# A change to a kernel

A Trainium2 kernel in raw Bass. Each change is traced through the code before it is run; then its result is given, and at the end why.

## The inputs

From the reference program:

~~~python
kernel_name = 'mk_prb_d1_jaxref_r4_ea2a1b'
~~~

The reference program's inputs, by name, type and shape:

~~~text
L0_attn_u: float32 [1, 2048, 1024]
L0_attn_Lambda_ri: float32 [64, 2]
L0_attn_p_ri: float32 [64, 2]
L0_attn_q_ri: float32 [64, 2]
L0_attn_Vc_ri: float32 [64, 64, 2]
L0_attn_Ct_ri: float32 [1, 64, 2]
L0_attn_Bp: float32 [64, 1]
L0_attn_D: float32 [1]
L0_attn_log_step: float32 [1]
L0_ffn_gate_Wq: int32 [2752, 512]
L0_ffn_up_Wq: int32 [2752, 512]
L0_ffn_down_Wq: int32 [1024, 1376]
L0_ffn_gate_scale: float32 [2752, 16]
L0_ffn_gate_zero: float32 [2752, 16]
L0_ffn_up_scale: float32 [2752, 16]
L0_ffn_up_zero: float32 [2752, 16]
L0_ffn_down_scale: float32 [1024, 43]
L0_ffn_down_zero: float32 [1024, 43]
~~~

## The kernel

This version passes the check below. Parts that the changes do not touch are left out, as marked.

~~~python
import numpy as np
import concourse.bass as bass
from concourse import mybir
from contextlib import ExitStack
S, H, I, NS = 2048, 1024, 2752, 64
P = 128
SB = 512
GROUP = 64
NG = 10
NT = 21
TAIL = 96
TB = 64
KH = 4
KC = 11
NU = 44
L = H
M8 = L // P
EPS = 1e-5
XS_LOG = 8
XS, WS, HS = 2.0 ** XS_LOG, 2.0 ** 10, 2.0 ** -2
A11, A12, S2, S1, S3, S4, A22 = range(7)
# ... lines 22 to 27 stand in the diff
W_POS = {j: i for i, j in enumerate(W_ORDER)}
D_POS = {j: i for i, j in enumerate(D_ORDER)}
LAST_POS = {j: i for i, j in enumerate(LAST_ORDER)}
T_ORDER = (T1, T3, T2, T4)
T_POS = {j: i for i, j in enumerate(T_ORDER)}
E_ORDER = (A11, S3)
L_ORDER = (A12, A22, S1, S2, S4)
E_POS = {j: i for i, j in enumerate(E_ORDER)}
L_POS = {j: i for i, j in enumerate(L_ORDER)}
H_PLACE = {A11: (0, 0), S3: (0, 0), S2: (0, 0), S1: (0, 1), A12: (1, 0), S4: (1, 0), A22: (1, 1)}
W_PLACE = {B11: (0, 0), T1: (0, 0), B21: (0, 1), T4: (0, 1), T3: (1, 0), B22: (1, 1), T2: (1, 1)}
def unit(t, p):
    if t < 2:
        return 2 * p + t
    if t == 20:
        return 43 if p else 40
    if t == 21:
        return 41 + p
    return 4 * (t // 2) + 2 * (t % 2) + p
def products_before(n):
    return 7 * n if n <= 41 else 7 * 41 + 2 * (n - 41) + (5 if n > 43 else 0)
def full(n):
    return n if n <= 40 else 41
def full_before(n):
    return n - 1 if n <= 40 else 40
PHASE_A = products_before(NU)
# ... lines 54 to 79 left out
def s4_plus_int4_swiglu(nc, x_d, raw_gate, raw_up, raw_v, raw_down, raw_tail,
# ... lines 81 to 86 left out
    with ctx:
        def sem(name):
            return ctx.enter_context(nc.semaphore(name))
        BASE, END = 1152, 229344
        ctx.enter_context(nc.sbuf_tensor("arena", [P, (END - BASE) // 4 - 8], f32))
        size = {f32: 4, i32: 4, f16: 2}
        def at(name, shape, dt, place):
            n = size[dt]
            for d in shape[1:]:
                n *= d
            assert place % 32 == 0 and place + n <= END - BASE, (name, place, n)
            return nc.alloc_sbuf_tensor_at(name, shape, dt, offset=BASE + place)
        K1 = 1024
        W0 = 0
        X0 = W0 + 60 * K1
        H0 = X0 + 112 * K1
        S0 = H0 + 42 * K1
        wf = at("wf", [P, 2, 2, 2, 512], f32, W0)
        raw = at("raw", [P, 2, 512], i32, W0 + 16 * K1)
        sz = at("sz", [P, 2, 2, 512], f32, W0 + 20 * K1)
        ds = at("ds", [P, 2, 2, 512], f16, W0 + 28 * K1)
# ... lines 108 to 114 stand in the diff
        g1 = at("g1", [P, SB], f32, H0 + 8 * K1)
        sil = at("sil", [P, SB], f32, H0 + 10 * K1)
        hf = [at(f"hf{p}", [P, 2, 2, SB], f32, H0 + (12 + 8 * p) * K1) for p in range(2)]
        hs = at("hs", [P, 7, 4, 2, P], f16, H0 + 28 * K1)
        x_first = [at(f"xa{q}", [P, 2, H], f32, X0 + (56 + 8 * q) * K1) for q in range(4)]
        sum_first = [at(f"xs{q}", [P, 4, SB], f32, X0 + (88 + 8 * q) * K1) for q in range(3)]
        x_second = [at(f"xb{q}", [P, 2, H], f32, H0 + (20 + 8 * q) * K1) for q in range(2)]
        sum_second = [at(f"xt{i}", [P, SB], f32, (H0 + (36 + 2 * i) * K1, W0 + 28 * K1)[i == 3]) for i in range(4)]
        w_place = [X0, X0 + 22 * K1, X0 + 56 * K1, X0 + 78 * K1, W0, W0 + 22 * K1, H0 + 20 * K1]
        wd = [at(f"wd{j}", [P, KC, 2, SB], f16, w_place[j]) for j in range(7)]
        h_place = [X0 + 44 * K1, X0 + 44 * K1 + 5632, X0 + 100 * K1, X0 + 100 * K1 + 5632]
        hr = [at(f"hr{i}", [P, KC, 2, P], f16, h_place[i]) for i in range(4)]
        acc = [at(f"acc{s}", [P, 2, H], f32, H0 + 8 * K1 * s) for s in range(2)]
        xc = [at(f"xc{i}", [P, 2, 2, KH, P], f16, W0 + (44 + 4 * i) * K1) for i in range(2)]
        us = [at(f"us{i}", [P, 2, KH, P], f16, W0 + (52 + 2 * i) * K1) for i in range(2)]
        ctmp = at("ctmp", [P, SB], f32, W0 + 56 * K1)
        kshift = at("kshift", [P, 2, SB], f32, W0 + 52 * K1)
        strip = [at(f"strip{i}", [P, 2, SB], f16, (H0 + 16 * K1, H0 + 18 * K1, W0 + 58 * K1)[i]) for i in range(3)]
        flip = at("flip", [P, P], f32, X0 + 55 * K1)
        place = [S0]
        def small(name, shape, dt=f32):
# ... lines 136 to 138 left out
            t = at(name, shape, dt, place[0])
# ... lines 140 to 167 left out
        px = [ctx.enter_context(nc.psum_tensor(f"px{i}", [P, SB], f32)) for i in range(2)]
        py = [ctx.enter_context(nc.psum_tensor(f"py{i}", [P, SB], f32)) for i in range(2)]
        pz = [ctx.enter_context(nc.psum_tensor(f"pz{i}", [P, SB], f32)) for i in range(2)]
        pv = [ctx.enter_context(nc.psum_tensor(f"pv{i}", [P, SB], f32)) for i in range(2)]
        banks = (px, py, pz)
        kpad = nc.dram_tensor("kpad", [2, P + L // 2], f32, kind="Internal").ap()
        h_d = nc.dram_tensor("h_d", [8, 7, P, KC, 2 * P], f16, kind="Internal").ap()
        w_d = nc.dram_tensor("w_d", [7, P, KC, 2 * SB], f16, kind="Internal").ap()
        xc_d = nc.dram_tensor("xc_d", [2, 2, P, 2, 2, KH, SB], f16, kind="Internal").ap()
        x_in = [sem(f"x_in{i}") for i in range(6)]
        slab_in = [sem(f"slab_in{i}") for i in range(2)]
        ident_in, par_in, tab_in, angle_in, xc_out = (sem(n) for n in ("ident_in", "par_in", "tab_in", "angle_in", "xc_out"))
        stat_done, rstd_done, xn_done, xsum_done, xt_done, xhi_done, xlo_done = \
# ... lines 181 to 188 stand in the diff
        hs_out = [sem(f"hs_out{j}") for j in range(7)]
        dve_order, pool_order, wzero_done = sem("dve_order"), sem("pool_order"), sem("wzero_done")
        step_done, cauchy_done, s4_read, dft_done, kzero_done, kt_done, krow_done = \
            (sem(n) for n in ("step_done", "cauchy_done", "s4_read", "dft_done", "kzero_done", "kt_done", "krow_done"))
        resolvent_done, roots_done, kcol_done, kabs_done, kscale_done = \
            (sem(n) for n in ("resolvent_done", "roots_done", "kcol_done", "kabs_done", "kscale_done"))
        kpad_out, kshift_in, flip_in, flip_done, strip_hi, strip_done = \
            (sem(n) for n in ("kpad_out", "kshift_in", "flip_in", "flip_done", "strip_hi", "strip_done"))
        wd_in = [sem(f"wd_in{j}") for j in range(7)]
        hr_in = [sem(f"hr_in{i}") for i in range(4)]
        acc_in = [sem(f"acc_in{s}") for s in range(2)]
        xc_in = [sem(f"xc_in{i}") for i in range(2)]
        out_done = [sem(f"out_done{s}") for s in range(2)]
        down_done, acc_done, conv_done, conv_added, u_hi, u_done, a_hi, a_done, csum_done = \
            (sem(n) for n in ("down_done", "acc_done", "conv_done", "conv_added", "u_hi", "u_done", "a_hi", "a_done", "csum_done"))
# ... lines 204 to 206 left out
        def w_dest(t, j, part):
            return wo[t % 2][:, j, part, :].rearrange("p (a w) -> p a w", a=2)
# ... lines 209 to 219 left out
        def x_dest(q, j, part):
            return xo[q // 4][:, j, part, :, (q % 4) * P:(q % 4 + 1) * P]
        def head_bank(n):
            return (pv[0], pv[1], px[1], py[1], pz[1])[n % 5] if n < 28 else pv[n % 2]
# ... lines 224 to 242 left out
        def _(sp):
# ... lines 244 to 290 left out
            def store_xc(p, blk, kh, j):
                sp.dma_start(xc_d[p, blk, :, kh, :, :, :].rearrange("p a k s -> p (a k s)"),
                             xo[p][:, j, :, :, :].rearrange("p a k s -> p (a k s)")).then_inc(xc_out, 16)
# ... lines 294 to 308 left out
            for h2 in range(2):
                for i, src in enumerate((lam_d, p_d, q_d, ct_d)):
# ... lines 311 to 334 left out
            for g in range(1, NG):
# ... lines 336 to 345 left out
                if g > 1:
                    store_w(g - 2, T4)
# ... lines 348 to 355 left out
                if g > 1:
                    store_w(g - 2, T2)
# ... lines 358 to 391 left out
            store_w(NG - 2, T4)
# ... lines 393 to 398 left out
            store_w(NG - 2, T2)
# ... lines 400 to 409 left out
            store_w(NG, T2)
            def load_wd(j, k0, k1):
                if k0 == 0:
                    q = split_place(NG - 2, j)
                    sp.wait_ge(ds_out[split_slot(q)], 16 * (SPLIT_TURN[q] + 1))
                if k1 == KC:
                    for g in (NG - 1, NG):
                        q = split_place(g, j)
                        sp.wait_ge(ds_out[split_slot(q)], 16 * (SPLIT_TURN[q] + 1))
                sp.dma_start(wd[j][:, k0:k1, :, :].rearrange("p k a w -> p (k a w)"),
                             w_d[j, :, k0:k1, :].rearrange("p k w -> p (k w)")).then_inc(wd_in[j], 16)
# ... lines 421 to 454 left out
            sp.wait_ge(prod_done, products_before(42))
# ... lines 456 to 462 left out
            load_wd(0, KC - 2, KC)
            store_w(NG, T4)
# ... lines 465 to 468 left out
            load_wd(1, KC - 2, KC)
            for j in (T2, T3, T4):
                store_w(NG - 1, j)
            sp.wait_ge(prod_done, PHASE_A)
            load_hr(0, 1, 0)
            load_hr(0, 1, 1)
            sp.wait_ge(hf_done, 88)
# ... lines 476 to 481 left out
            for n in range(2):
                sp.dma_start(kshift[:, n, :], bass.AP(kpad.tensor, n * (P + L // 2) + 1, [[1, P], [1, SB]]))\
                    .then_inc(kshift_in, 16)
            load_wd(2, KC - 2, KC)
# ... lines 486 to 490 left out
            load_wd(3, 0, KC)
            load_hr(0, 3, 0)
            load_hr(0, 3, 1)
            load_wd(4, 0, KC)
# ... lines 495 to 497 left out
            load_wd(5, 0, KC)
# ... lines 499 to 505 left out
            load_wd(6, 0, KC)
# ... lines 507 to 531 left out
        def _(pool):
# ... lines 533 to 543 left out
            def x_sums(q):
# ... lines 545 to 550 left out
                a11, a12, a21, a22 = (x[:, h, c * SB:(c + 1) * SB] for h in range(2) for c in range(2))
                o1, o3, o2, o4 = (x_sum(q, i) for i in range(4))
                pool.tensor_tensor(o1, a21, a22, ALU.add).then_inc(xsum_done, 1)
# ... lines 554 to 578 left out
            def c22(n):
                pool.wait_ge(snap_done, 4 * full(n) + 4)
                pool.tensor_tensor(u3[:, :], u3[:, :], s5[:, :], ALU.add).then_inc(u2_done, 1)
# ... lines 582 to 597 left out
            w_low(0, T2)
            x_sums(3)
            w_low(0, T4)
# ... lines 601 to 613 left out
            w_low(1, T2)
            w_low(1, T4)
# ... lines 616 to 628 left out
            for j in (T2, T4):
# ... lines 630 to 633 left out
            for g in range(1, NG):
# ... lines 635 to 644 left out
                if g > 1:
                    d_low(g - 2, T4)
# ... lines 647 to 655 left out
                w_low(2 * g + 1, T2)
                w_low(2 * g + 1, T4)
                if g > 1:
                    d_low(g - 2, T2)
# ... lines 660 to 674 left out
                w_low(2 * g + 2, T2)
                w_low(2 * g + 2, T4)
# ... lines 677 to 693 left out
            d_low(NG - 2, T4)
# ... lines 695 to 699 left out
            d_low(NG - 2, T2)
# ... lines 701 to 709 left out
            d_low(NG, T2)
# ... lines 711 to 716 left out
            d_low(NG, T4)
# ... lines 718 to 722 left out
            d_low(NG - 1, T2)
            d_low(NG - 1, T3)
            d_low(NG - 1, T4)
# ... lines 726 to 728 left out
        def _(act):
            act.dma_start(ident[:, :], ident_d).then_inc(ident_in, 16)
            def normalize(q):
                act.wait_ge(rstd_done, q + 1)
                x = x_tiles(q)
                for h in range(2):
                    c = 2 * q + h
                    act.activation(x[:, h, :], x[:, h, :], ACT.Identity, scale=rstd[:, c:c + 1],
                                   bias=nmr[:, c:c + 1]).then_inc(xn_done, 1)
            def x_high(q, j):
                n = 7 * q + j
                act.wait_ge(xt_done, n + 1)
                act.activation(x_dest(q, j, 0), head_bank(n)[:, :].rearrange("p (k s) -> p k s", k=KH),
                               ACT.Copy).then_inc(xhi_done, 1)
            def w_high(t, j):
                if j in T_POS:
                    act.wait_ge(wsum_done, 4 * t + T_POS[j] + 1)
# ... lines 746 to 759 stand in the diff
                if j in T_POS:
                    act.wait_ge(dsum_done, sum_place(g, j) + 1)
                else:
                    half_, kh = W_PLACE[j]
                    act.wait_ge(deq_done, down_slab(g, kh, half_) + 1)
                    if g == NG and kh == 1:
                        act.wait_ge(wzero_done, 1)
                if SPLIT_TURN[q]:
                    act.wait_ge(ds_out[split_slot(q)], 16 * SPLIT_TURN[q])
                act.activation(d_dest(q)[:, 0, :], d_place_of(g, j), ACT.Copy).then_inc(dhi_done, 1)
            def h_high(g, p, j):
                n = unit(2 * g + H_PLACE[j][0], p)
                if j == S3:
                    act.wait_ge(hs3_done, 2 * g + p + 1)
                elif j in (S1, S2, S4):
                    act.wait_ge(hsum_done, 3 * (2 * g + p) + (S1, S2, S4).index(j) + 1)
                else:
                    act.wait_ge(hf_done, 2 * n + H_PLACE[j][1] + 1)
                    if g == NG and j in (A12, A22):
                        act.wait_ge(hzero_done, p + 1)
                if g + p > 0:
                    act.wait_ge(hs_out[j], 16 * (2 * g + p))
# ... lines 782 to 809 stand in the diff
                    act.wait_ge(hf_done, 2 * n)
                act.activation(sil[:, :], px[n % 2][:, :], ACT.Silu, scale=1.0 / (XS * WS)).then_inc(sil_done, 1)
            def load_wd(j):
                q = split_place(NG - 2, j)
                act.wait_ge(ds_out[split_slot(q)], 16 * (SPLIT_TURN[q] + 1))
                act.dma_start(wd[j][:, 0:KC - 2, :, :].rearrange("p k a w -> p (k a w)"),
                              w_d[j, :, 0:KC - 2, :].rearrange("p k w -> p (k w)")).then_inc(wd_in[j], 16)
            def silu_tail(n):
                act.wait_ge(prod_done, products_before(n) + 1)
                act.wait_ge(hf_done, 2 * n)
                act.activation(g1[P - TB:P, :], px[n % 2][0:TB, :], ACT.Silu, scale=1.0 / (XS * WS)).then_inc(sil_done, 1)
                act.wait_ge(prod_done, products_before(n) + 2)
                act.activation(sil[P - TB:P, :], py[n % 2][0:TB, :], ACT.Silu, scale=1.0 / (XS * WS)).then_inc(sil_done, 1)
            normalize(0)
            normalize(1)
            w_high(0, B11)
            w_high(0, B21)
# ... lines 827 to 829 left out
            w_high(0, B22)
            w_high(0, T1)
            w_high(0, T3)
# ... lines 833 to 835 left out
            w_high(0, T2)
            w_high(0, T4)
            for j in range(7):
                x_high(2, j)
            for j in range(7):
                x_high(3, j)
            normalize(4)
            snap_s1(0)
            w_high(1, B11)
            w_high(1, B21)
# ... lines 846 to 855 stand in the diff
            x_high(4, 6)
            silu_first(0)
            w_high(1, B22)
            w_high(1, T1)
            w_high(1, T3)
            for j in range(0, 2):
                x_high(5, j)
            w_high(1, T2)
            w_high(1, T4)
            for j in range(2, 4):
                x_high(5, j)
            silu_second(0)
            normalize(6)
            for j in range(4, 7):
                x_high(5, j)
            snap_s1(1)
# ... lines 872 to 881 stand in the diff
            silu_first(1)
            for j in range(7):
                x_high(7, j)
            silu_second(1)
            h_high(0, 0, A11)
# ... lines 887 to 896 stand in the diff
            h_high(0, 0, S4)
            silu_second(2)
            w_high(2, B11)
# ... lines 900 to 909 stand in the diff
            silu_first(3)
            w_high(2, T2)
            w_high(2, T4)
            for g in range(1, NG):
                n = 4 * g
                silu_second(n - 1)
                if g > 1:
                    h_high(g - 1, 0, S2)
                    h_high(g - 1, 0, S4)
                snap_s1(n)
                h_high(g - 1, 1, A12)
# ... lines 921 to 930 stand in the diff
                snap_u3(n)
                w_high(2 * g + 1, B22)
                h_high(g - 1, 1, S1)
                w_high(2 * g + 1, T1)
                silu_second(n)
                w_high(2 * g + 1, T3)
                snap_s1(n + 1)
                h_high(g - 1, 1, S2)
# ... lines 939 to 947 stand in the diff
                    d_high(g - 2, T2)
                snap_u3(n + 1)
                h_high(g - 1, 1, S4)
                d_high(g - 1, B11)
                h_high(g, 0, S3)
                silu_second(n + 1)
# ... lines 954 to 963 stand in the diff
                h_high(g, 1, S3)
                w_high(2 * g + 2, T1)
                silu_second(n + 2)
                h_high(g, 0, A12)
                w_high(2 * g + 2, T3)
# ... lines 969 to 977 stand in the diff
                h_high(g, 0, S1)
            silu_second(39)
            h_high(NG - 1, 0, S2)
            h_high(NG - 1, 0, S4)
            snap_s1(40)
# ... lines 983 to 992 stand in the diff
            d_high(NG - 2, T4)
            h_high(NG - 1, 1, S1)
            silu_second(40)
            h_high(NG - 1, 1, S2)
            d_high(NG - 2, T3)
            h_high(NG, 0, A11)
            d_high(NG - 2, T2)
# ... lines 1000 to 1002 left out
            load_wd(0)
# ... lines 1004 to 1009 left out
            d_high(NG, T2)
            silu_tail(42)
            load_wd(1)
            d_high(NG - 1, B11)
            h_high(NG, 0, S1)
            h_high(NG, 0, S2)
            snap_s1(43)
# ... lines 1017 to 1028 stand in the diff
            d_high(NG - 1, T1)
            silu_second(43)
            d_high(NG - 1, T2)
            d_high(NG - 1, T3)
            d_high(NG - 1, T4)
            for j in (A11, S3, S1, S2, S4):
                h_high(NG, 1, j)
            act.wait_ge(kscale_done, 1)
            scale = ksc[:, 0:1].bitcast(f32)
            act.wait_ge(flip_done, 1)
            act.activation(strip[0][:, 0, :], pv[0][:, :], ACT.Copy, scale=scale).then_inc(strip_hi, 1)
            act.wait_ge(flip_done, 2)
            act.activation(strip[1][:, 0, :], pv[1][:, :], ACT.Copy, scale=scale).then_inc(strip_hi, 1)
            act.wait_ge(csum_done, 1)
            act.activation(strip[2][:, 0, :], ctmp[:, :], ACT.Copy, scale=scale).then_inc(strip_hi, 1)
            for n in range(16):
                if n % 2 == 1:
                    act.wait_ge(csum_done, 1 + n + n // 2 + 1)
                    act.activation(xc[1][:, 0, 0, :, :].rearrange("p k s -> p (k s)"), ctmp[:, :], ACT.Copy)\
# ... lines 1048 to 1051 left out
                act.activation(us[n % 2][:, 0, :, :].rearrange("p k s -> p (k s)"), ctmp[:, :], ACT.Copy)\
                    .then_inc(u_hi, 1)
        @block.tensor
        def _(pe):
            pe.wait_ge(ident_in, 16)
            def x_transposes(q, j):
                n = 7 * q + j
                if j in HT:
                    h, c = HT[j]
                    pe.wait_ge(xn_done, 2 * q + h + 1)
                    src = x_tiles(q)[:, h, c * SB:(c + 1) * SB]
# ... lines 1063 to 1068 left out
                for kk in range(KH):
# ... lines 1070 to 1072 left out
            def products(n, t, p, j):
                if n == 0:
                    pe.wait_ge(xlo_done, 22 + j)
                if n == 2:
                    pe.wait_ge(xlo_done, 50 + j)
                if p == 0:
                    pe.wait_ge(wlo_done, 7 * t + W_POS[j] + 1)
                if j == 0 and n == 43:
# ... lines 1081 to 1108 stand in the diff
                            for wp, xp in ((0, 0), (0, 1), (1, 0)):
                                done = pe.matmul(bank[:, :], wo[1][:, vj, wp, k * P:(k + 1) * P], xo[p][:, xj, xp, k, :],
                                                 start=(i == 0 and k == 0 and wp == 0 and xp == 0),
                                                 stop=(i == 1 and k == KH - 1 and wp == 1))
                    done.then_inc(prod_done, 1)
            def s4_steps(n):
                if 9 <= n < 9 + M8:
                    m = n - 9
# ... lines 1117 to 1121 left out
                    pe.wait_ge(tab_in, 48)
                    pe.matmul(pv[1][:, 0:2 * M8], dft[:, 0, :], e[:, 1:3, :], start=True, stop=False)
                    pe.matmul(pv[1][:, 0:2 * M8], dft[:, 1, :], e[:, 0:2, :], start=False, stop=True)\
                        .then_inc(dft_done, 1)
                if n == 20:
                    pe.wait_ge(kcol_done, 1)
                    pe.transpose(pv[0][0:M8, 0:P], kcol[:, :], ident[:, :]).then_inc(kt_done, 1)
            for q in range(4):
# ... lines 1130 to 1138 stand in the diff
                if n < 4:
# ... lines 1140 to 1152 stand in the diff
                slot = 2 * (n % 2) + s
                bank = banks[BANK[j]][s]
                if sp_ == 0:
                    pe.wait_ge(wd_in[j], 32 if j < 3 else 16)
                pe.wait_ge(hr_in[slot], 16 * (n // 2 + 1))
                base = 14 * sp_ + s + 1
                if j == 0:
                    if sp_ == 0:
                        pe.wait_ge(hf_done, 2 * (42 + s) + (2 if s else 1))
                    else:
                        pe.wait_ge(acc_done, base - 14 + 12)
                if j == 1:
                    if sp_ == 0:
                        pe.wait_ge(hf_done, 2 * (42 + s) + 2)
# ... lines 1167 to 1172 left out
                for k in range(KC):
                    for hp, wp in ((0, 0), (0, 1), (1, 0)):
                        done = pe.matmul(bank[:, :], hr[slot][:, k, hp, :], wd[j][:, k, wp, :],
                                         start=(OPENS[j] and k == 0 and hp == 0 and wp == 0),
                                         stop=(k == KC - 1 and hp == 1), skip_group_check=not OPENS[j])
                done.then_inc(down_done, 1)
            def conv(c):
# ... lines 1180 to 1193 left out
                for c4 in range(KH):
                    for up, wp in ((0, 0), (0, 1), (1, 0)):
# ... lines 1196 to 1199 left out
                        done = pe.matmul(bank[:, c4 * P:SB], u, strip[kind][:, wp, 0:SB - c4 * P],
                                         start=(c4 == 0 and up == 0 and wp == 0), stop=(c4 == KH - 1 and up == 1))
# ... lines 1202 to 1217 left out
        def _(dve):
# ... lines 1219 to 1223 left out
            def x_stats(q):
# ... lines 1225 to 1227 left out
                for h in range(2):
                    for c in range(2):
                        done = dve.bn_stats(stats[:, h, c, :], x[:, h, c * SB:(c + 1) * SB])
# ... lines 1231 to 1236 left out
                dve.tensor_scalar(vs[:, c], mv[:, c, 1], XS ** -2, EPS * XS ** -2, ALU.mult, ALU.add)\
                    .then_inc(stat_done, 1)
            def x_low(q, j):
                n = 7 * q + j
                dve.wait_ge(xhi_done, n + 1)
                dve.tensor_tensor(x_dest(q, j, 1), head_bank(n)[:, :].rearrange("p (k s) -> p k s", k=KH),
                                  x_dest(q, j, 0), ALU.subtract).then_inc(xlo_done, 1)
            def dequantize(m, w):
# ... lines 1245 to 1250 left out
                dve.scalar_tensor_tensor(out=w, in0=w, scalar=WS, in1=sz[:, slot, 0:1, :].broadcast_to((P, 2, 512)),
# ... lines 1252 to 1260 left out
            def down_words(g, h):
                if g >= 1:
                    dve.wait_ge(dlo_done, split_place(g - 1, T2 if h else T4) + 1)
                dequantize(slab_down(g, h), wf[:, 1, h, :, :])
            def tail_words(kh, h):
# ... lines 1266 to 1278 left out
                dve.scalar_tensor_tensor(out=w, in0=w, scalar=WS, in1=sz[p0:P, slot, 0, :],
                                         op0=ALU.mult, op1=ALU.mult).then_inc(deq_done, 1)
            def t_sum(t, j):
# ... lines 1282 to 1289 left out
                if j == T2:
# ... lines 1291 to 1293 left out
                if j == T4:
# ... lines 1295 to 1299 left out
            def d_sum(g, j):
# ... lines 1301 to 1305 left out
                if j == T3:
                    if g == NG:
                        dve.wait_ge(wzero_done, 1)
                    dve.tensor_tensor(b12, b22, b12, ALU.subtract).then_inc(dsum_done, 1)
                if j == T2:
                    dve.wait_ge(dlo_done, split_place(g, B22) + 1)
                    dve.wait_ge(dsum_done, sum_place(g, T1) + 1)
                    dve.tensor_tensor(b22, b22, b11, ALU.subtract).then_inc(dsum_done, 1)
# ... lines 1314 to 1328 stand in the diff
                if g >= 1:
                    dve.wait_ge(llo_done, 5 * (2 * (g - 1) + p) + ((4, 3), (5, 2))[t % 2][b])
            def h_first(n, t, p):
                dve.wait_ge(sil_done, 2 * n + 1)
                dve.wait_ge(u1_done, full(n) + 1)
                h_free(n, t, p, 0)
                dve.scalar_tensor_tensor(out=hf[p][:, t % 2, 0, :], in0=u2[:, :], scalar=HS / (XS * WS), in1=g1[:, :],
                                         op0=ALU.mult, op1=ALU.mult).then_inc(hf_done, 1)
            def h_second(n, t, p):
                dve.wait_ge(sil_done, 2 * n + 2)
                dve.wait_ge(u2_done, full(n) + 1)
                h_free(n, t, p, 1)
                dve.scalar_tensor_tensor(out=hf[p][:, t % 2, 1, :], in0=u3[:, :], scalar=HS / (XS * WS), in1=sil[:, :],
                                         op0=ALU.mult, op1=ALU.mult).then_inc(hf_done, 1)
            def h_tail(n, p):
                r = slice(P - TB, P)
                dve.wait_ge(sil_done, 2 * n + 1)
                dve.wait_ge(hzero_done, p + 1)
                dve.scalar_tensor_tensor(out=hf[p][r, 1, 0, :], in0=px[n % 2][r, :], scalar=HS / (XS * WS), in1=g1[r, :],
                                         op0=ALU.mult, op1=ALU.mult).then_inc(hf_done, 1)
                dve.wait_ge(sil_done, 2 * n + 2)
                dve.scalar_tensor_tensor(out=hf[p][r, 1, 1, :], in0=py[n % 2][r, :], scalar=HS / (XS * WS), in1=sil[r, :],
                                         op0=ALU.mult, op1=ALU.mult).then_inc(hf_done, 1)
            def h_s3(g, p):
                n = unit(2 * g, p)
                dve.wait_ge(hf_done, 2 * n + 2)
# ... lines 1355 to 1357 left out
            def h_s12(g, p):
                q = 2 * g + p
                n = max(unit(2 * g, p), unit(2 * g + 1, p))
                a, a21, a22 = hf[p][:, 0, 0, :], hf[p][:, 0, 1, :], hf[p][:, 1, 1, :]
                dve.wait_ge(hf_done, 2 * n + 2)
                if g == NG:
                    dve.wait_ge(hzero_done, p + 1)
                dve.tensor_tensor(a21, a21, a22, ALU.add).then_inc(hsum_done, 1)
# ... lines 1366 to 1374 left out
            def numerators():
# ... lines 1376 to 1380 left out
                link(dve.tensor_reduce(par[:, 4, :], t3, AX.X, ALU.add))
# ... lines 1382 to 1398 left out
                dve.tensor_tensor(v[0], m[0], m[1], ALU.add)
# ... lines 1400 to 1410 left out
            def resolvent(m):
# ... lines 1412 to 1419 left out
                dve.scalar_tensor_tensor(out=im, in0=co, scalar=sc[:, 4:5], in1=im, op0=ALU.mult, op1=ALU.add)
                link(dve.scalar_tensor_tensor(out=res, in0=si, scalar=sc[:, 6:7], in1=res, op0=ALU.mult, op1=ALU.add))
                dve.tensor_tensor(re, re, re, ALU.mult)
                link(dve.tensor_tensor(im, im, im, ALU.mult))
                link(dve.tensor_tensor(re, re, im, ALU.add))
# ... lines 1425 to 1430 left out
            def roots():
# ... lines 1432 to 1436 left out
                mul, add, sub = ALU.mult, ALU.add, ALU.subtract
# ... lines 1438 to 1444 left out
                dve.tensor_tensor(t[2], t[2], t[3], add)
                link(dve.tensor_scalar(t[4], t[4], 1.0, None, add))
                dve.tensor_tensor(t[6], t[4], t[4], mul)
                link(dve.tensor_tensor(t[7], t[5], t[5], mul))
                link(dve.tensor_tensor(t[6], t[6], t[7], add))
# ... lines 1450 to 1455 left out
                dve.tensor_tensor(t[8], t[8], t[9], add)
# ... lines 1457 to 1466 left out
                link(dve.tensor_tensor(e[:, 2, :], t[2], t[3], add))
                dve.tensor_scalar(e[:, 0, :], e[:, 2, :], -1.0, None, mul).then_inc(roots_done, 1)
            def kernel_columns():
# ... lines 1470 to 1476 left out
                link(dve.tensor_reduce(kcol[:, :], prod, AX.X, ALU.add))
                dve.tensor_tensor(kcol[0:1, 0:1], kcol[0:1, 0:1], d_sb[:, :], ALU.add).then_inc(kcol_done, 1)
# ... lines 1479 to 1481 left out
            def kernel_scale():
# ... lines 1483 to 1487 left out
                dve.tensor_scalar(ksc[:, 1:2], ksc[:, 0:1], -13.0 - XS_LOG, None, ALU.add)
                link(dve.tensor_scalar(ksc[:, 0:1], ksc[:, 0:1], -1.0, 267.0, ALU.mult, ALU.add))
# ... lines 1490 to 1518 left out
            t_sum(0, T2)
            t_sum(0, T4)
            for j in range(7):
                x_low(2, j)
            x_stats(4)
            for j in range(7):
                x_low(3, j)
            gate(1)
# ... lines 1527 to 1533 stand in the diff
            x_low(4, 6)
            t_sum(1, T1)
            t_sum(1, T3)
            for j in range(2):
                x_low(5, j)
            c12(0)
            t_sum(1, T2)
            h_first(0, 0, 0)
            t_sum(1, T4)
            x_stats(6)
            for j in range(2, 4):
                x_low(5, j)
            h_second(0, 0, 0)
            for j in range(4, 7):
                x_low(5, j)
# ... lines 1549 to 1555 stand in the diff
                x_low(7, j)
            c12(1)
            h_first(1, 1, 0)
            for j in range(2, 7):
                x_low(7, j)
# ... lines 1561 to 1567 stand in the diff
            h_first(2, 0, 1)
# ... lines 1569 to 1575 stand in the diff
            c12(3)
            t_sum(2, T4)
            h_first(3, 1, 1)
            for g in range(1, NG):
                n = 4 * g
                h_second(n - 1, 2 * g - 1, 1)
                gate(2 * g + 1)
# ... lines 1583 to 1589 stand in the diff
                t_sum(2 * g + 1, T3)
                s4_work(n)
                c12(n)
                h_first(n, 2 * g, 0)
# ... lines 1594 to 1600 stand in the diff
                s4_work(n + 1)
                c12(n + 1)
# ... lines 1603 to 1609 stand in the diff
                h_s3(g, 1)
                s4_work(n + 2)
                c12(n + 2)
                h_first(n + 2, 2 * g + 1, 0)
# ... lines 1614 to 1620 stand in the diff
                d_sum(g - 1, T3)
                h_s4(g, 0)
                s4_work(n + 3)
                c12(n + 3)
                h_first(n + 3, 2 * g + 1, 1)
            h_second(39, 2 * NG - 1, 1)
            gate(21)
# ... lines 1628 to 1634 stand in the diff
            h_s4(NG - 1, 1)
            c12(40)
            h_first(40, 2 * NG, 0)
            h_second(40, 2 * NG, 0)
            h_s3(NG, 0)
            tail_words(0, 1)
            h_tail(41, 0)
            tail_words(1, 1)
            for j in T_ORDER:
                d_sum(NG, j)
            down_words(NG - 1, 0)
            h_s12(NG, 0)
# ... lines 1647 to 1653 stand in the diff
            h_first(43, 2 * NG, 1)
            h_second(43, 2 * NG, 1)
            h_s3(NG, 1)
            h_s12(NG, 1)
            h_s4(NG, 1)
            def add_product(sp_, j, s):
                if j == 0:
                    dve.wait_ge(acc_in[s], 32 * (sp_ + 1))
                h, c = ((0, 0), (0, 0), (0, 1), (1, 1), (1, 1), (0, 1), (1, 0))[j]
                part = acc[s][:, h, c * SB:(c + 1) * SB]
# ... lines 1664 to 1670 left out
                dve.scalar_tensor_tensor(out=part, in0=banks[BANK[j]][s][:, :], scalar=1.0 / (WS * HS), in1=part,
                                         op0=ALU.mult, op1=ALU.add).then_inc(acc_done, 1)
            def strips():
                scale = ksc[:, 0:1].bitcast(f32)
                dve.wait_ge(flip_done, 2)
                for i in range(2):
                    dve.wait_ge(strip_hi, i + 1)
                    dve.scalar_tensor_tensor(out=strip[i][:, 1, :], in0=pv[i][:, :], scalar=scale, in1=strip[i][:, 0, :],
                                             op0=ALU.mult, op1=ALU.subtract).then_inc(strip_done, 1)
                link(dve.tensor_copy(ctmp[:, :], pv[0][:, :]))
                dve.tensor_tensor(ctmp[:, :], pv[1][:, :], ctmp[:, :], ALU.add).then_inc(csum_done, 1)
                dve.wait_ge(csum_done, 1)
                dve.wait_ge(strip_hi, 3)
                dve.scalar_tensor_tensor(out=strip[2][:, 1, :], in0=ctmp[:, :], scalar=scale, in1=strip[2][:, 0, :],
                                         op0=ALU.mult, op1=ALU.subtract).then_inc(strip_done, 1)
            def a21(n):
# ... lines 1687 to 1691 left out
                link(dve.tensor_tensor(ctmp[:, :], ctmp[:, :], s1l, ALU.add))
# ... lines 1693 to 1696 left out
            def u_sum(n):
# ... lines 1698 to 1708 left out
                link(dve.tensor_tensor(t, eh, oh, ALU.add))
                link(dve.tensor_tensor(t, t, el, ALU.add))
                dve.tensor_tensor(t, t, ol, ALU.add).then_inc(csum_done, 1)
# ... lines 1712 to 1717 left out
            def add_conv(c, products):
# ... lines 1719 to 1727 left out
                if kind == 0:
                    link(dve.scalar_tensor_tensor(out=even, in0=bank[:, :], scalar=plus, in1=even,
                                                  op0=ALU.mult, op1=ALU.add))
                    dve.scalar_tensor_tensor(out=odd, in0=bank[:, :], scalar=minus, in1=odd,
                                             op0=ALU.mult, op1=ALU.add).then_inc(conv_added, 1)
                elif kind == 1:
                    dve.wait_ge(conv_added, c)
                    late = acc[s][:, h, 2:H:2]
                    link(dve.scalar_tensor_tensor(out=late, in0=bank[:, 0:SB - 1], scalar=plus, in1=late,
                                                  op0=ALU.mult, op1=ALU.add))
                    dve.scalar_tensor_tensor(out=odd, in0=bank[:, :], scalar=minus, in1=odd,
                                             op0=ALU.mult, op1=ALU.add).then_inc(conv_added, 1)
                else:
                    dve.wait_ge(conv_added, c)
                    dve.scalar_tensor_tensor(out=odd, in0=bank[:, :], scalar=plus, in1=odd,
                                             op0=ALU.mult, op1=ALU.add).then_inc(conv_added, 1)
# ... lines 1744 to 1783 left out
def _proj_sz(scale, zero):
    order = _columns()
    t = np.stack([scale[order].T, zero[order].T]).reshape(2, 4, 4, I)
    main = t[..., :NT * P].reshape(2, 4, 4, NT, P).transpose(3, 2, 0, 1, 4).reshape(NT, 4, 1024)
    return main, t[..., NT * P:]
def _down_sz(scale, zero):
    t = np.stack([scale.T, zero.T]).reshape(2, I // GROUP, 2, 512)
# ... lines 1791 to 1820 left out
~~~

## The check

Each version is built for the chip and then run in the instruction-level simulator with its race detector on. The run must end, and the outputs must be finite and agree with the reference within bounds. A version can fail by a data race, a semaphore race, a deadlock, NaN or inf, wrong values, a read of memory that it has not written, or a refusal by the build. The simulator fills memory that was never written with NaN and refuses most reads of bytes that still belong to an earlier tile.

## Change 1, to the kernel above

~~~diff
--- before.py
+++ after.py
@@ -22,6 +22,8 @@
 B11, B21, T2, T1, T3, B22, T4 = range(7)
 BANK = (0, 1, 0, 2, 0, 2, 0)
 OPENS = (True, True, False, True, False, False, False)
+TURN = (0, 3, 2, 1, 4, 5, 6)
+TURN_POS = {j: i for i, j in enumerate(TURN)}
 W_ORDER = (B11, B21, B22, T1, T3, T2, T4)
 D_ORDER = (B11, B21, B22, T1, T4, T3, T2)
 LAST_ORDER = (B11, B21, B22, T1, T2, T3, T4)
@@ -108,7 +110,6 @@
         wo = [at(f"wo{i}", [P, 7, 2, 512], f16, W0 + (32 + 14 * i) * K1) for i in range(2)]
         ds_more = at("ds_more", [P, 4, 2, 512], f16, W0 + 52 * K1)
         xo = [at(f"xo{p}", [P, 7, 2, KH, SB], f16, X0 + 56 * K1 * p) for p in range(2)]
-        s1 = at("s1", [P, SB], f32, H0)
         u2 = at("u2", [P, SB], f32, H0 + 2 * K1)
         s5 = at("s5", [P, SB], f32, H0 + 4 * K1)
         u3 = at("u3", [P, SB], f32, H0 + 6 * K1)
@@ -181,8 +182,8 @@
             (sem(n) for n in ("stat_done", "rstd_done", "xn_done", "xsum_done", "xt_done", "xhi_done", "xlo_done"))
         deq_done, whi_done, wlo_done, wsum_done = (sem(n) for n in ("deq_done", "whi_done", "wlo_done", "wsum_done"))
         dhi_done, dlo_done, dsum_done = (sem(n) for n in ("dhi_done", "dlo_done", "dsum_done"))
-        prod_done, snap_done, g1_done, u1_done, sil_done, u2_done, hf_done = \
-            (sem(n) for n in ("prod_done", "snap_done", "g1_done", "u1_done", "sil_done", "u2_done", "hf_done"))
+        prod_done, snap_done, u1_done, sil_done, u2_done, hf_done = \
+            (sem(n) for n in ("prod_done", "snap_done", "u1_done", "sil_done", "u2_done", "hf_done"))
         ehi_done, elo_done, lhi_done, llo_done, hs3_done, hsum_done, hzero_done = \
             (sem(n) for n in ("ehi_done", "elo_done", "lhi_done", "llo_done", "hs3_done", "hsum_done", "hzero_done"))
         ds_out = [sem(f"ds_out{i}") for i in range(6)]
@@ -746,14 +747,14 @@
                 else:
                     act.wait_ge(deq_done, (slab_up(t) if j == B22 else slab_gate(t)) + 1)
                 if t >= 2:
-                    act.wait_ge(prod_done, products_before(unit(t - 2, 1)) + j + 1)
+                    act.wait_ge(prod_done, products_before(unit(t - 2, 1)) + TURN_POS[j] + 1)
                 act.activation(w_dest(t, j, 0), w_place_of(j), ACT.Copy).then_inc(whi_done, 1)
             def v_high(j):
                 if j == 2:
                     act.wait_ge(wsum_done, 4 * 21 + 1)
                 else:
                     act.wait_ge(deq_done, slab_gate(21) + 1)
-                act.wait_ge(prod_done, products_before(unit(19, 1)) + j + 1)
+                act.wait_ge(prod_done, products_before(unit(19, 1)) + TURN_POS[j] + 1)
                 act.activation(w_dest(21, j, 0), v_source(j), ACT.Copy).then_inc(whi_done, 1)
             def d_high(g, j):
                 q = split_place(g, j)
@@ -782,28 +783,30 @@
                 act.activation(hs[:, j, :, 0, :], h_place_of(p, j), ACT.Copy)\
                     .then_inc(ehi_done if j in E_POS else lhi_done, 1)
             def snap_s1(n):
-                act.wait_ge(prod_done, products_before(n) + 1)
+                act.wait_ge(prod_done, products_before(n) + TURN_POS[0] + 1)
+                if n == 43:
+                    act.wait_ge(hf_done, 2 * (n - 2) + 2)
+                act.activation(py[n % 2][:, :], px[n % 2][:, :], ACT.Copy).then_inc(snap_done, 1)
+            def snap_s5(n):
+                act.wait_ge(prod_done, products_before(n) + TURN_POS[3] + 1)
                 if n >= 1:
-                    act.wait_ge(g1_done, full(n))
-                act.activation(s1[:, :], px[n % 2][:, :], ACT.Copy).then_inc(snap_done, 1)
+                    act.wait_ge(u2_done, full(n))
+                act.activation(s5[:, :], pz[n % 2][:, :], ACT.Copy).then_inc(snap_done, 1)
             def snap_u2(n):
-                act.wait_ge(prod_done, products_before(n) + 3)
+                act.wait_ge(prod_done, products_before(n) + TURN_POS[2] + 1)
                 if n >= 1:
                     act.wait_ge(hf_done, 2 * full_before(n) + 1)
                 act.activation(u2[:, :], px[n % 2][:, :], ACT.Copy).then_inc(snap_done, 1)
-            def snap_s5(n):
-                act.wait_ge(prod_done, products_before(n) + 4)
-                if n >= 1:
-                    act.wait_ge(u2_done, full(n))
-                act.activation(s5[:, :], pz[n % 2][:, :], ACT.Copy).then_inc(snap_done, 1)
             def snap_u3(n):
-                act.wait_ge(prod_done, products_before(n) + 5)
+                act.wait_ge(prod_done, products_before(n) + TURN_POS[4] + 1)
                 if n >= 1:
                     act.wait_ge(hf_done, 2 * full_before(n) + 2)
                 act.activation(u3[:, :], px[n % 2][:, :], ACT.Copy).then_inc(snap_done, 1)
             def silu_first(n):
-                act.wait_ge(g1_done, full(n) + 1)
-                act.activation(g1[:, :], g1[:, :], ACT.Silu, scale=1.0 / (XS * WS)).then_inc(sil_done, 1)
+                act.wait_ge(prod_done, products_before(n) + TURN_POS[1] + 1)
+                if n >= 1:
+                    act.wait_ge(hf_done, 2 * full_before(n) + 1)
+                act.activation(g1[:, :], py[n % 2][:, :], ACT.Silu, scale=1.0 / (XS * WS)).then_inc(sil_done, 1)
             def silu_second(n):
                 act.wait_ge(prod_done, products_before(n) + 7)
                 if n >= 1:
@@ -846,10 +849,10 @@
             for j in range(2):
                 x_high(4, j)
             normalize(5)
-            snap_u2(0)
+            snap_s5(0)
             for j in range(2, 4):
                 x_high(4, j)
-            snap_s5(0)
+            snap_u2(0)
             for j in range(4, 6):
                 x_high(4, j)
             snap_u3(0)
@@ -872,10 +875,10 @@
             for j in range(0, 2):
                 x_high(6, j)
             normalize(7)
-            snap_u2(1)
+            snap_s5(1)
             for j in range(2, 4):
                 x_high(6, j)
-            snap_s5(1)
+            snap_u2(1)
             for j in range(4, 7):
                 x_high(6, j)
             snap_u3(1)
@@ -887,10 +890,10 @@
             snap_s1(2)
             h_high(0, 0, A12)
             h_high(0, 0, S3)
-            snap_u2(2)
+            snap_s5(2)
             h_high(0, 0, A22)
             h_high(0, 0, S1)
-            snap_s5(2)
+            snap_u2(2)
             h_high(0, 0, S2)
             snap_u3(2)
             silu_first(2)
@@ -900,10 +903,10 @@
             snap_s1(3)
             w_high(2, B21)
             h_high(0, 1, A11)
-            snap_u2(3)
+            snap_s5(3)
             w_high(2, B22)
             w_high(2, T1)
-            snap_s5(3)
+            snap_u2(3)
             w_high(2, T3)
             h_high(0, 1, S3)
             snap_u3(3)
@@ -921,10 +924,10 @@
                 if g > 1:
                     d_high(g - 2, T1)
                 w_high(2 * g + 1, B11)
-                snap_u2(n)
+                snap_s5(n)
                 h_high(g - 1, 1, A22)
                 w_high(2 * g + 1, B21)
-                snap_s5(n)
+                snap_u2(n)
                 silu_first(n)
                 if g > 1:
                     d_high(g - 2, T4)
@@ -939,9 +942,9 @@
                 if g > 1:
                     d_high(g - 2, T3)
                 h_high(g, 0, A11)
+                snap_s5(n + 1)
+                w_high(2 * g + 1, T2)
                 snap_u2(n + 1)
-                w_high(2 * g + 1, T2)
-                snap_s5(n + 1)
                 silu_first(n + 1)
                 w_high(2 * g + 1, T4)
                 if g > 1:
@@ -954,10 +957,10 @@
                 h_high(g, 1, A11)
                 snap_s1(n + 2)
                 w_high(2 * g + 2, B11)
-                snap_u2(n + 2)
+                snap_s5(n + 2)
                 w_high(2 * g + 2, B21)
                 d_high(g - 1, B21)
-                snap_s5(n + 2)
+                snap_u2(n + 2)
                 silu_first(n + 2)
                 snap_u3(n + 2)
                 w_high(2 * g + 2, B22)
@@ -969,9 +972,9 @@
                 snap_s1(n + 3)
                 h_high(g, 0, A22)
                 w_high(2 * g + 2, T2)
+                snap_s5(n + 3)
+                w_high(2 * g + 2, T4)
                 snap_u2(n + 3)
-                w_high(2 * g + 2, T4)
-                snap_s5(n + 3)
                 silu_first(n + 3)
                 snap_u3(n + 3)
                 d_high(g - 1, B22)
@@ -983,10 +986,10 @@
             v_high(0)
             v_high(1)
             v_high(2)
-            snap_u2(40)
+            snap_s5(40)
             h_high(NG - 1, 1, A12)
             d_high(NG - 2, T1)
-            snap_s5(40)
+            snap_u2(40)
             silu_first(40)
             h_high(NG - 1, 1, A22)
             snap_u3(40)
@@ -1017,12 +1020,12 @@
             d_high(NG - 1, B21)
             h_high(NG, 0, S4)
             d_high(NG, T3)
-            snap_u2(43)
-            load_wd(2)
+            snap_s5(43)
             d_high(NG, T4)
             h_high(NG, 1, A12)
-            snap_s5(43)
+            snap_u2(43)
             silu_first(43)
+            load_wd(2)
             h_high(NG, 1, A22)
             snap_u3(43)
             d_high(NG - 1, B22)
@@ -1081,28 +1084,25 @@
                     pe.wait_ge(hf_done, 2 * (n - 2) + 2)
                 elif j == 0 and n >= 2:
                     pe.wait_ge(sil_done, 2 * (n - 2) + 2)
-                if j == 1 and 2 <= n < 43:
-                    pe.wait_ge(g1_done, n - 1)
                 if j == 3 and n >= 2:
                     pe.wait_ge(u1_done, min(n, 41) - 1)
-                if j in (2, 4, 5, 6):
-                    pe.wait_ge(snap_done, 4 * full(n) + {2: 1, 4: 2, 5: 3, 6: 4}[j])
+                if j in (1, 2, 4, 5, 6):
+                    pe.wait_ge(snap_done, 4 * full(n) + {1: 1, 2: 1, 4: 3, 5: 2, 6: 4}[j])
                 bank = banks[BANK[j]][n % 2]
+                if j == 0 and n < 2:
+                    pe.matmul(py[n][:, :], wo[t % 2][:, 0, 0, 0:P], xo[p][:, 0, 0, 0, :], start=True, stop=True)
                 for k in range(KH):
                     for wp, xp in ((0, 0), (0, 1), (1, 0)):
                         done = pe.matmul(bank[:, :], wo[t % 2][:, j, wp, k * P:(k + 1) * P], xo[p][:, j, xp, k, :],
-                                         start=(OPENS[j] and k == 0 and wp == 0 and xp == 0),
-                                         stop=(k == KH - 1 and wp == 1), skip_group_check=not OPENS[j])
+                                         start=(j in (0, 3) and k == 0 and wp == 0 and xp == 0),
+                                         stop=(k == KH - 1 and wp == 1), skip_group_check=j not in (0, 3))
                 done.then_inc(prod_done, 1)
             def tail_products(n, p):
                 for b in range(2):
                     bank = banks[b][n % 2]
                     if p == 0:
                         pe.wait_ge(wlo_done, 7 * 21 + 2 + b)
-                    if b == 0:
-                        pe.wait_ge(sil_done, 2 * (n - 2) + 2)
-                    else:
-                        pe.wait_ge(g1_done, n - 1)
+                    pe.wait_ge(sil_done, 2 * (n - 2) + 2)
                     parts = ((A11, 0), (A12, 1)) if b == 0 else ((S1, 0), (A22, 2))
                     for i, (xj, vj) in enumerate(parts):
                         for k in range(KH):
@@ -1130,9 +1130,9 @@
                 for j in range(7):
                     x_transposes(q, j)
             for n in range(2):
-                for j in range(7):
+                for i, j in enumerate(TURN):
                     products(n, n, 0, j)
-                    b = 7 * n + j
+                    b = 7 * n + i
                     x_transposes(4 + 2 * b // 7, 2 * b % 7)
                     x_transposes(4 + (2 * b + 1) // 7, (2 * b + 1) % 7)
             for n in range(2, 41):
@@ -1140,13 +1140,13 @@
                     t, p = n - 2, 1
                 else:
                     t, p = 2 * (n // 4) + (n % 4) // 2, n % 2
-                for j in range(7):
+                for j in TURN:
                     products(n, t, p, j)
                     if j == 3:
                         s4_steps(n)
             tail_products(41, 0)
             tail_products(42, 1)
-            for j in range(7):
+            for j in TURN:
                 products(43, 20, 1, j)
             def down(sp_, j, s):
                 n = 7 * sp_ + j
@@ -1314,15 +1314,9 @@
                 if j == T4:
                     dve.wait_ge(dsum_done, sum_place(g, T2) + 1)
                     dve.tensor_tensor(b21, b21, b22, ALU.subtract).then_inc(dsum_done, 1)
-            def c11(n):
-                dve.wait_ge(prod_done, products_before(n) + 2)
-                dve.wait_ge(snap_done, 4 * full(n) + 1)
-                if n >= 1:
-                    dve.wait_ge(hf_done, 2 * n - 1)
-                dve.tensor_tensor(g1[:, :], py[n % 2][:, :], s1[:, :], ALU.add).then_inc(g1_done, 1)
             def c12(n):
-                dve.wait_ge(prod_done, products_before(n) + 6)
-                dve.wait_ge(snap_done, 4 * full(n) + 2)
+                dve.wait_ge(prod_done, products_before(n) + TURN_POS[5] + 1)
+                dve.wait_ge(snap_done, 4 * full(n) + 3)
                 dve.tensor_tensor(u2[:, :], pz[n % 2][:, :], u2[:, :], ALU.add).then_inc(u1_done, 1)
             def h_free(n, t, p, b):
                 g = t // 2
@@ -1527,7 +1521,6 @@
             for j in range(2):
                 x_low(4, j)
             x_stats(5)
-            c11(0)
             for j in range(2, 6):
                 x_low(4, j)
             up(1)
@@ -1549,7 +1542,6 @@
             x_stats(7)
             for j in range(2):
                 x_low(6, j)
-            c11(1)
             for j in range(2, 7):
                 x_low(6, j)
             for j in range(2):
@@ -1561,7 +1553,6 @@
             h_second(1, 1, 0)
             h_s3(0, 0)
             gate(2)
-            c11(2)
             h_s12(0, 0)
             c12(2)
             h_s4(0, 0)
@@ -1569,7 +1560,6 @@
             h_second(2, 0, 1)
             up(2)
             h_s3(0, 1)
-            c11(3)
             t_sum(2, T1)
             t_sum(2, T3)
             t_sum(2, T2)
@@ -1583,7 +1573,6 @@
                 if g > 1:
                     d_sum(g - 2, T2)
                     d_sum(g - 2, T4)
-                c11(n)
                 h_s12(g - 1, 1)
                 up(2 * g + 1)
                 t_sum(2 * g + 1, T1)
@@ -1594,7 +1583,6 @@
                 h_second(n, 2 * g, 0)
                 t_sum(2 * g + 1, T2)
                 t_sum(2 * g + 1, T4)
-                c11(n + 1)
                 h_s4(g - 1, 1)
                 down_words(g - 1, 0)
                 h_s3(g, 0)
@@ -1603,7 +1591,6 @@
                 h_first(n + 1, 2 * g, 1)
                 h_second(n + 1, 2 * g, 1)
                 gate(2 * g + 2)
-                c11(n + 2)
                 up(2 * g + 2)
                 t_sum(2 * g + 2, T1)
                 t_sum(2 * g + 2, T3)
@@ -1614,7 +1601,6 @@
                 h_second(n + 2, 2 * g + 1, 0)
                 t_sum(2 * g + 2, T2)
                 t_sum(2 * g + 2, T4)
-                c11(n + 3)
                 down_words(g - 1, 1)
                 h_s12(g, 0)
                 d_sum(g - 1, T1)
@@ -1628,7 +1614,6 @@
             v_sum()
             d_sum(NG - 2, T2)
             d_sum(NG - 2, T4)
-            c11(40)
             h_s12(NG - 1, 1)
             tail_words(0, 0)
             tail_words(1, 0)
@@ -1647,7 +1632,6 @@
             h_tail(42, 1)
             h_s4(NG, 0)
             down_words(NG - 1, 1)
-            c11(43)
             for j in T_ORDER:
                 d_sum(NG - 1, j)
             c12(43)
~~~

### Trace

1. Hunks in order.
- `TURN = (0,3,2,1,4,5,6)` and `TURN_POS`: product order inside a unit.
- Buffer `s1` (H0) and semaphore `g1_done` are removed.
- `w_high`/`v_high`: prod_done targets use `TURN_POS`.
- `snap_s1` copies px to py (PSUM to PSUM). Snapshot order becomes s1, s5, u2, u3. `silu_first` reads py and writes g1.
- ACT schedule: `snap_s5` and `snap_u2` swap in every phase; `load_wd(2)` moves behind `silu_first(43)`.
- PE: j=1 waits snap_done; a filler matmul goes into py[0] and py[1]; start flags are limited to j 0 and 3; tail waits change; loops use `TURN`.
- DVE: `c11` is gone everywhere; `c12` waits snap +3.

2. Accumulator contents. px receives j = 0, 2, 4, 6 in that order, as before. pz receives 3, then 5. py holds the px snapshot after j=0, then j=1 adds. Old g1 was py + s1; the new py is the same sum. The snapshots still match: s5 is pz after j=3 (prod +2), u2 is px after j=2 (+3), u3 is px after j=4 (+5), and `c12` reads pz after j=5 (`TURN_POS[5]+1` = 6).

3. Does j=1 with start False really add onto data ScalarE wrote? The Trainium skill's PSUM page says engine writes leave the written bits alone, and a matmul without first_mm adds only where the bit is set. The filler `pe.matmul(py[n][:, :], wo..0:P, xo.., start=True, stop=True)` covers 128 partitions and 512 columns, so all bits of py[0] and py[1] are set. Later units leave them set. `tail_products(41)` starts py[1] with a full-width matmul and sets them again before unit 43. A start in px or pz clears only its own bank. The seed survives.

4. Filler hazards. For n=0 it follows the xlo_done >= 22 and wlo_done >= 1 waits, so both operands are written. py[0] is not a head bank. For n=1, py[1] was a head bank, last for transpose 23. Product (0, j=6) waited xlo_done >= 28, so both ScalarE and VectorE reads are over. `snap_s1(n)` waits for the inc on j=0's last matmul, issued after the filler, and the TensorE page says matmuls complete in program order.

5. PSUM ordering in a middle unit, n=20. snap_done base is 80. j=0 is followed by snap_s1 (81). j=3 writes pz[0] while ScalarE works on px[0] and py[0], different banks. j=2 waits 81, j=1 waits 81, j=4 waits 83 (u2 snapped), j=5 waits 82 (s5 snapped), j=6 waits 84. `silu_first` needs prod +4 and reads py[0] while PE is in px or pz. `c12` needs 83, which covers both the s5 read of pz and the fresh u2. No two engines share a bank.

6. Reuse of py two units later. `snap_s1(22)` overwrites py[0]. It waits for product (22, 0), which waits sil_done >= 2*20+2 = 42, which is silu_second(20), behind silu_first(20) on ScalarE. The old g1_done wait is not missed. pz: j=3 still waits u1_done >= n-1; for n=43 that is 40, so c12(39), the last reader of pz[1], is done.

7. Tails. Unit 41 uses px[1], py[1] after sil_done 80; unit 42 uses px[0], py[0] after 82. The last readers were silu_first(39) and (40) for py and silu_second(39) and (40) for px, covered. `h_tail(41)` reads py[1] and ends at hf_done 84; `snap_s1(43)` waits 2*41+2 = 84 before overwriting it. snap_done for 43 is 4*41+1 = 165, and 41 full units came before.

8. Is g1 free for `silu_first(43)`? Its own wait is only 2*40+1 = 81, while `h_tail(42)` reads g1 at increment 85. The removed `c11(43)` waited 2*43-1 = 85. This looks like a race. ScalarE, however, runs `h_high(NG, 1, A12)` first: unit(21, 1) = 42, so `act.wait_ge(hf_done, 2 * n + H_PLACE[j][1] + 1)` is 85. That statement precedes snap_u2(43) and silu_first(43) in the queue, so the read of g1 has finished. For ordinary n the wait is 2(n-1)+1, which is h_first(n-1).

9. `load_wd(2)` overwrites 9*2048 = 18432 bytes at X0+56K, xo[1] slots 0, 1 and part of 2 (8 KiB each). Last readers are unit 43's j = 0, 2, 1, the latest at prod +4. `silu_first(43)` waits prod +4 ahead of the load; the old spot, behind only +3, would have left j=1 open. The remainder loads after PHASE_A.

10. Weight slots. `w_high(t, j)` must follow product j of unit(t-2, 1). For t=2, unit(0,1)=2 and j=1 needs 14+4 = 18, the fourth product, correct. For t=21, unit(19,1)=39; v slots 0, 1, 2 wait 274, 277, 276. Readers wait wlo_done 7t+W_POS+1: j=3 needs 7t+4, j=2 needs 7t+6, both produced independently of the unit consuming them.

11. Deadlock in the head. n=0: PE runs j0, xt(4,0..1), j3, xt(4,2..3), j2, xt(4,4..5), j1, xt(4,6),(5,0), j4. ScalarE runs snap_s1, x_high(4,0..1), snap_s5 (prod 2), x_high(4,2..3), snap_u2 (prod 3), x_high(4,4..5), snap_u3 (prod 5). Each item needs only earlier ones. n=1: x_high(6,6) comes before snap_u3(1), and x_high(7,0) follows silu_first(1), which needs prod 11. That is already issued, so the pv banks free in time. n=2, j=3 waits xlo_done 53; x_low(7,3) follows only unit 1 work.

12. Deadlock through `snap_s5` moving earlier. It needs c22(n-1) on Pool, whose surroundings are partly left out. Could Pool sit behind something ScalarE now issues later? In the loop, DVE's h_second(n-1), which needs c22(n-1), precedes the gate or t_sum feeding the w_high now behind snap_s5(n) (T2 for n+1, T4 for n+3). For n=40, v_high(0) already depends on gate(21), after h_second(39). So the old kernel already required c22 that early.

13. `s4_steps(n)` now runs after the second product. Some of its waits are left out. If it waits on s4_work(n), DVE's predecessors need at most w_high(2g+1, B11), for n+1 h_high(g, 0, A11), for n+2 w_high(2g+2, B11) and for n+3 h_high(g, 0, A12), which ScalarE issues before the snap_s5 of that unit. No cycle appears in printed lines.

14. Phase B: down j=1 waits hf_done 86 or 88, after silu_first(43) has read py[1]. `OPENS` is unchanged there. In the shown code no reader of `s1` or `g1_done` remains; left-out lines cannot be checked.

15. Weighing: no fault survives. The riskiest new accesses are ScalarE's seed in py, closed by the start=True filler, and g1 in unit 43, closed by the hf_done 85 wait in h_high(NG, 1, A12). The forecast is that the version passes; the residual risk lies in left-out waits.

Verdict before the run: it passes the check (chance of passing: 86 in 100).

### Result

The version passed the check. It also gave the right result on a Trainium2 chip.

## Why change 1 passed

A near version failed with a data race:

~~~text
RaceCondition: Single-core race (core 0)
WRITE(wd2_81) without proper synchronization with prior op READ(xo1_57) which is PE instruction #3804, but this WRITE is only synchronized with PE instructions through #3801. The current op is SDMA packets on HWDGE queue of Activation (qActDynamicHW) engines 0,1,2,3,4,5,6,7,8,9,10,11,12,13,14,15 (#3 on engine 0).
Prior Instruction I-8516 :  PE Matmult out=[dt.float32@px1_set:[[512, 128], [1, 512]]] in=[dt.float16@xo1_57_set+8192:[[28672, 128], [1, 512]], dt.float16@wo0_53_set+2560:[[7168, 128], [1, 128]]] start_tensor_calc=False stop_tensor_calc=False tile_size=(128, 128) tile_position=(0, 0) 
[cut]
~~~

From that version to this one:

~~~diff
--- before.py
+++ after.py
@@ -1022,9 +1022,9 @@
             d_high(NG, T3)
             snap_s5(43)
-            load_wd(2)
             d_high(NG, T4)
             h_high(NG, 1, A12)
             snap_u2(43)
             silu_first(43)
+            load_wd(2)
             h_high(NG, 1, A22)
             snap_u3(43)
~~~

The easiest place to break was `load_wd(2)`. It writes 9 × 2048 = 18432 bytes at X0+56K. That is `xo[1]` slots 0 and 1 and the first 2048 bytes of slot 2.

In unit 43, `for j in TURN` reads those slots with products j = 0, 2 and 1, which finish at prod +1, +3 and +4. The load must follow the fourth product. In this version it stands behind `silu_first(43)`, whose wait is `products_before(n) + TURN_POS[1] + 1`, that is +4.

The near version issued the load right behind `snap_s5(43)`, which waits only `TURN_POS[3] + 1` = 2. The message fits. The read has element offset 8192 = 2 × 4096, slot 2. The weight offset 2560 = 2 × 1024 + 512 is slot 2, wp = 1, k = 0, and the output is px1. That is the third matmul of j = 2. Synchronization reached #3801, likely the last matmul of j = 3, and 3801 + 3 = 3804. Moving the one line closes this pair and the j = 1 reads.

The new accumulation in `py` also holds. By the Trainium skill's PSUM page, a matmul without first_mm adds to ScalarE's data where the bit is set. The filler with `start=True` sets all 512 columns. The `hf_done` wait of 85 in `h_high(NG, 1, A12)` protects `g1`.

The trace in hindsight. The forecast was right. Step 9 decided it: it named the bytes, the readers and the +4 wait that the near version lacked. Step 9 has one false phrase, "the old spot, behind only +3": after the swap that spot follows `snap_s5(43)`, whose wait is +2, so j = 2 was open as well as j = 1, and j = 2 is the read in the message. Steps 3 and 8 close the other real risks with correct counts. Steps 12 and 13 rested partly on left-out lines (Pool's order, the waits of `s4_steps`); the pass settles that no deadlock or race was found there. The chip run separately gave the right result, including the `py` seed.

To carry over. When a change reorders the products of a unit, recount for each DMA that overwrites their operands which product is the last reader, and check that the wait ahead of the DMA on its issuing queue reaches that product's place in the new order.
